# A change to a kernel

A Trainium2 kernel in raw Bass. Each change is traced through the code before it is run; then its result is given, and at the end why.

## The inputs

From the reference program:

~~~python
kernel_name = 'mk_vit_tower_postln_d1_tok_img768_r4_9e1d5a'
~~~

The reference program's inputs, by name, type and shape:

~~~text
x: float32 [16, 3, 64, 64]
L0_tok_W0: float32 [64, 48]
L0_tok_b0: float32 [64]
L0_tok_W1: float32 [64, 192]
L0_tok_b1: float32 [64]
L0_tok_W2: float32 [64, 768]
L0_tok_b2: float32 [64]
L0_tok_Wf: float32 [192, 192]
L0_tok_bf: float32 [192]
L0_tok_idx0: int32 [4096]
L0_tok_idx1: int32 [1024]
L0_tok_idx2: int32 [256]
L0_attn_Wq: float32 [192, 192]
L0_attn_Wk: float32 [192, 192]
L0_attn_Wv: float32 [192, 192]
L0_attn_Wo: float32 [192, 192]
L0_attn_Wg: float32 [192, 192]
L0_attn_lr_weight: float32 [12, 1, 192]
L0_attn_lr_bias: float32 [12, 1]
L0_attn_learnable_token_idx: float32 [16]
L0_attn_norm_weight: float32 [12, 16]
L0_attn_norm_bias: float32 [12, 16]
L0_attn_post_norm_weight: float32 [192]
L0_attn_post_norm_bias: float32 [192]
L0_attn_W1: float32 [12, 16, 64]
L0_attn_b1: float32 [12, 1, 64]
L0_attn_W2: float32 [12, 64, 16]
L0_attn_b2: float32 [12, 1, 16]
L0_ffn_w1: float32 [192, 96]
L0_ffn_b1: float32 [96]
L0_ffn_w2: float32 [96, 8]
L0_ffn_b2: float32 [8]
L0_ffn_down_w: float32 [8, 192, 256]
L0_ffn_down_b: float32 [8, 256]
L0_ffn_up_w: float32 [8, 256, 192]
L0_ffn_gamma: float32 [192]
L0_ffn_beta: float32 [192]
~~~

## The kernel

This version passes the check below. Parts that the changes do not touch are left out, as marked.

~~~python
import numpy as np
import concourse.bass as bass
from concourse import mybir
from contextlib import ExitStack
F32 = mybir.dt.float32
U32 = mybir.dt.uint32
ALU = mybir.AluOpType
ACT = mybir.ActivationFunctionType
AX = mybir.AxisListType.X
P = 128
B, T, W = 16, 256, 192
NH, D, F = 12, 16, 64
# ... lines 13 to 34 left out
def rsqrt(nc, step, own, y, a, x, var, eps, tag, scale=1.0):
    V = nc.vector
# ... lines 37 to 66 left out
def tokenizer(nc, A, hT, LR, ident):
# ... lines 68 to 81 left out
    with ExitStack() as ctx:
# ... lines 83 to 120 left out
        with nc.Block() as block:
# ... lines 122 to 237 left out
                    q = nc.tensor.transpose(pb[:, u * NH:(u + 1) * NH], LE[:, u * P:(u + 1) * P], ident[0:NH, 0:NH])
                q.then_inc(filled, 1)
            @block.scalar
            def _(act):
                def job(k, out, in_, func=ACT.Copy, **kw):
                    act.wait_ge(filled, k + 1)
                    nc.scalar.activation(out, in_, func, **kw).then_inc(act_emptied, 1)
                for k in range(4):
                    job(J_T1 + k, X1T[:, k // 2, (k % 2) * BANK:(k % 2 + 1) * BANK], bank[(J_T1 + k) % NBANK][0:K1, :])
                for k in range(4):
                    job(J_T2 + k, X2T[:, 2 * k:2 * k + 2, :].rearrange("p j n -> p (j n)"),
                        bank[(J_T2 + k) % NBANK][0:K2, :])
                x0 = X0T[:].rearrange("p (b t n) -> p b t n", b=B, t=2)
                for k in range(8):
                    job(J_T0 + k, x0[:, 4 * (k // 2):4 * (k // 2) + 4, k % 2, :],
                        bank[(J_T0 + k) % NBANK][0:K0, :].rearrange("p (b n) -> p b n", b=4))
                act.wait_ge(weights_loaded, 16 * 13)
                for k in range(8):
                    job(J_Y0 + k, YA[0:EMB, k * BANK:(k + 1) * BANK], bank[(J_Y0 + k) % NBANK][0:EMB, :],
                        ACT.Identity, bias=bias01[0:EMB, 0:1])
                for i in range(NS // 2):
                    if i >= 2:
                        act.wait_ge(h_stored[i % 2], 32 * (i // 2))
                    k = J_H + 3 * i
                    job(k, HA[:, i % 2, :], bank[k % NBANK][:, :])
                    job(k + 2, LE[:, i * BANK:(i + 1) * BANK], bank[(k + 2) % NBANK][0:NH, :], ACT.Exp, scale=-1.0)
            @block.vector
            def _(dve):
                dve.wait_ge(weights_loaded, 16 * 13)
                for k in range(2):
                    dve.wait_ge(filled, J_Y1 + k + 1)
                    nc.vector.tensor_scalar(Y1[EMB:P, 8 * k:8 * k + 8, 1:T1 + 1],
                                            bank[(J_Y1 + k) % NBANK][EMB:P, :].rearrange("p (b t) -> p b t", b=8),
                                            bias01[EMB:P, 0:1], None, ALU.add).then_inc(dve_emptied, 1)
                dve.wait_ge(filled, J_Y2 + 1)
                nc.vector.tensor_scalar(Y2[:, :, 1:T2 + 1],
                                        bank[J_Y2 % NBANK][0:EMB, 0:B * T2].rearrange("p (b t) -> p b t", b=B),
                                        bias2[:, 0:1], None, ALU.add).then_inc(dve_emptied, 1)
                for Y, rows, t in ((Y1, slice(EMB, P), T1), (Y2, slice(0, EMB), T2)):
                    if t == T1:
                        dve.wait_ge(dve_emptied, 3)
                    nc.vector.tensor_copy(Y[rows, :, 0:1], Y[rows, :, 1:2]).then_inc(padded, 1)
                    nc.vector.tensor_copy(Y[rows, :, t + 1:t + 2], Y[rows, :, t:t + 1]).then_inc(padded, 1)
                dve.wait_ge(padded, 4)
                nc.vector.tensor_tensor(D1[EMB:P], Y1[EMB:P, :, 1:T1 + 2], Y1[EMB:P, :, 0:T1 + 1],
                                        ALU.subtract).then_inc(padded, 1)
                nc.vector.tensor_tensor(D2[:], Y2[:, :, 1:T2 + 2], Y2[:, :, 0:T2 + 1], ALU.subtract).then_inc(padded, 1)
                dve.wait_ge(padded, 6)
                for Y, Df, rows, t, out in ((Y1, D1, slice(EMB, P), T1, YA), (Y2, D2, slice(0, EMB), T2, YB)):
                    R = T // t
                    o = out[rows, :].rearrange("p (b k r) -> p b k r", b=B, r=R)
                    for r in range(R):
                        w = (r + 0.5) / R - 0.5
                        first = 0 if w < 0 else 1
                        w = w + 1.0 if w < 0 else w
                        q = nc.vector.scalar_tensor_tensor(o[:, :, :, r], Df[rows, :, first:first + t], w,
                                                           Y[rows, :, first:first + t], ALU.mult, ALU.add)
                    q.then_inc(levels_done, 1)
                for i in range(NS // 2):
                    k = J_H + 3 * i + 1
                    if i >= 2:
                        dve.wait_ge(h_stored[i % 2], 32 * (i // 2))
                    dve.wait_ge(filled, k + 1)
                    nc.vector.tensor_copy(HB[0:WB, i % 2, :], bank[k % NBANK][0:WB, :]).then_inc(dve_emptied, 1)
                dve.wait_ge(filled, J_LR + 1)
                nc.vector.tensor_scalar(LR[:], bank[J_LR % NBANK][:, 0:NU * NH], float(D), float(D),
                                        ALU.mult, ALU.add).then_inc(lr_steps, 1)
                dve.wait_ge(lr_steps, 1)
                nc.vector.reciprocal(LR[:], LR[:]).then_inc(lr_steps, 1)
                dve.wait_ge(lr_steps, 2)
SPARE = 3
JOBS = [("attn", 4, "dve"), ("z2", 4, "dve"), ("kqT", 6, "act"), ("z2b", 4, "act"), ("w2", 2, "dve"), ("m1", 3, "dve"),
        ("w2T", 2, "act"), ("gT", 3, "act"), ("proj", 2, "act"), ("gx", 2, "dve"), ("z1", 2, "dve"),
        ("z1b", 2, "dve"), ("w1", 2, "dve"), ("xT", 2, "act"), ("xbT", 2, "act"), ("b1", 2, "dve")]
SLOTS = [f"{n}{i}" for n, k, _ in JOBS for i in range(k)]
READER = {f"{n}{i}": r for n, k, r in JOBS for i in range(k)}
NJ = len(SLOTS)
PADDED = SLOTS + [None] * (-NJ % 4)
NP = len(PADDED)
SLOT_OF = {s: i for i, s in enumerate(PADDED) if s}
# ... lines 318 to 327 stand in the diff
def count_of(engine, job):
    if engine == "act":
        return ACT_STEPS.index(job) + 1
    return DVE_STEPS.index(DVE_OF.get(job, job)) + 1
def scan(nc, A, hT, attn, q_dram, LR, ident):
    with ExitStack() as ctx:
        sb = lambda name, shape: ctx.enter_context(nc.sbuf_tensor(name, shape, F32))
        two = lambda name, shape: [sb(f"{name}_{i}", shape) for i in range(2)]
        sem = lambda name: ctx.enter_context(nc.semaphore(name))
        HD, HF, HP = NH * D, NH * F, NH * P
        block_mask = sb("block_mask", [P, P])
        neg_tril = sb("neg_tril", [P, P])
        neg_last = sb("neg_last", [P, P])
        tok = sb("tok", [P, MB])
        half_last = sb("half_last", [P, 2])
        recip = sb("recip", [P, MB])
        lnw, lnb, lnw2 = sb("lnw", [P, HD]), sb("lnb", [P, HD]), sb("lnw2", [P, HD])
        WqkvA, WqkvB = sb("WqkvA", [P, 3 * W]), sb("WqkvB", [WB, 3 * W])
        w2_small = sb("w2_small", [P, NH // 2, D])
        W1s = two("W1s", [P, HF])
        b1s = two("b1s", [P, HF])
        W2s = two("W2s", [P, HP // 2])
        W2T = two("W2T", [P, HF])
        b2s = two("b2s", [P, HD])
        hA, hB = two("hA", [P, P]), two("hB", [WB, P])
        QKV = sb("QKV", [P, 3 * W])
        K_bd, Q_bd = two("K_bd", [P, HP]), sb("Q_bd", [P, HP])
        KT, QT = sb("KT", [P, HP]), two("QT", [P, HP])
        M1T, M2T = two("M1T", [P, HP]), sb("M2T", [P, HP])
        target, tt = two("target", [P, HD]), sb("tt", [P, HD])
        x, x_sq, arg, th = sb("x", [P, HF]), sb("x_sq", [P, HF]), sb("arg", [P, HF]), sb("th", [P, HF])
        tmp, dg = sb("tmp", [P, HF]), sb("dg", [P, HF])
        X2 = two("X2", [P, HF])
        X2T, XbT = two("X2Tr", [P, HF]), sb("XbT", [P, HF])
        xb, X2b = sb("xb", [P, HF]), sb("X2b", [P, HF])
        Zm, Zb, b2_copy = sb("Zm", [P, HP]), sb("Zb", [P, HP]), sb("b2_copy", [P, HD])
        z, zc, zs, xh, g = sb("z", [P, HD]), sb("zc", [P, HD]), sb("zs", [P, HD]), sb("xh", [P, HD]), sb("g", [P, HD])
        st = sb("st", [P, 8, NH])
        G2, G2bd, GT = two("G2v", [P, HD]), two("G2bd", [P, HP]), sb("GT", [P, HP])
        G1 = sb("G1v", [P, HF])
        out = two("scan_out", [P, HD])
        bank = [ctx.enter_context(nc.psum_tensor(f"scan_bank{i}", [P, BANK], F32)) for i in range(NBANK)]
        consts_loaded, consts_made, state_made = sem("consts_loaded"), sem("consts_made"), sem("state_made")
        pe_filled, act_done, dve_done, pool_done = sem("pe_filled"), sem("act_done"), sem("dve_done"), sem("pool_done")
        h_loaded = [sem("h_loaded0"), sem("h_loaded1")]
        out_stored = [sem("out_stored0"), sem("out_stored1")]
        q_stored, first_projected, first_copied = sem("q_stored"), sem("first_projected"), sem("first_copied")
        done = {"act": act_done, "dve": dve_done}
        per = {"act": len(ACT_STEPS), "dve": len(DVE_STEPS), "pool": len(POOL_STEPS), "pe": NJ}
        class Step:
            def __init__(self, i, c):
                self.i, self.c = i, c
                self.n, self.u, self.p = c % 2, (c - 1) % 2, c % 2
            def at(self, each, k, back=0):
                const = each * (self.c - back) + k
                return const if isinstance(self.i, int) else self.i * (2 * each) + const
        def bank_of(s, job):
            return bank[(s.c * NP + SLOT_OF[job]) % NBANK]
        def act_at(s, name, back=0):
            return s.at(per["act"], ACT_STEPS.index(name) + 1, back)
        def dve_at(s, name, back=0):
            return s.at(per["dve"], DVE_STEPS.index(name) + 1, back)
        def pool_at(s, name, back=0):
            return s.at(per["pool"], POOL_STEPS.index(name) + 1, back)
        def pe_at(s, job, back=0):
            return s.at(NJ, SLOTS.index(job) + 1, back)
        def steps(eng, first, body, last, sign_off=None):
            first(Step(0, 0))
            with eng.Fori(0, NU // 2) as i:
                body(Step(i, 1))
                body(Step(i, 2))
            last(Step(0, NU + 1))
        head = lambda ap, h, n: ap[:, h * n:(h + 1) * n]
        SPLIT = [(0, 2, 4, 6), (1, 3, 5, 7), (8, 10), (9, 11)]
        PLACE = {h: n for n, h in enumerate(h for hs in SPLIT for h in hs)}
        rows_of = lambda h: slice(F * (h % 2), F * (h % 2) + F)
        heads4 = lambda ap: ap.rearrange("p (h n) -> p h n", n=P)
        def split_view(ap, k):
            part = ap[:, 0:8 * P] if k < 2 else ap[:, 8 * P:]
            return part.rearrange("p (h two n) -> p two h n", two=2, n=P)[:, k % 2]
# ... lines 408 to 411 left out
        with nc.Block() as block:
# ... lines 413 to 463 left out
            def _(pe):
# ... lines 465 to 512 left out
                def xT(s):
                    pe.wait_ge(dve_done, dve_at(s, "x2"))
                    transposes(s, "xT", 0, X2[s.n], range(4))
                    transposes(s, "xT", 1, X2[s.n], range(4, 6))
# ... lines 517 to 525 left out
                def attn2(s):
# ... lines 527 to 529 left out
                def z2b(s):
                    pe.wait_ge(dve_done, dve_at(s, "attn3"))
# ... lines 532 to 536 left out
                def w2(s):
                    for k, qs in enumerate((range(4), range(4, 6))):
                        pb = free(s, f"w2{k}")
                        for m, q2 in enumerate(qs):
                            for par in range(2):
                                h = 2 * q2 + par
                                q = nc.tensor.matmul(pb[rows_of(par), m * P:(m + 1) * P], head(X2[s.p], h, F),
# ... lines 544 to 547 left out
                def skip(s, a, b=None):
                    pe.wait_ge(pe_filled, s.at(NJ, SLOTS.index(a)))
                    pe.sem_inc(pe_filled, (SLOTS.index(b) if b else NJ) - SLOTS.index(a))
                def first(s):
                    skip(s, "attn0", "kqT0")
                    kq(s)
                    skip(s, "z2b0", "m10")
                    m1(s)
                    w2T(s)
                    skip(s, "gT0", "proj0")
                    proj(s)
                    skip(s, "gx0", "z10")
                    z1(s)
                    skip(s, "z1b0", "xT0")
                    xT(s)
                    xbT(s)
                    skip(s, "b10")
                def body(s):
                    attn2(s)
# ... lines 567 to 581 left out
                    pe.wait_ge(dve_done, dve_at(s, "gx1"))
# ... lines 583 to 594 left out
                def last(s):
                    attn2(s)
                    skip(s, "z20", "z2b0")
# ... lines 598 to 607 left out
            def _(act):
                def skip(s, a, b=None):
                    act.wait_ge(act_done, s.at(per["act"], ACT_STEPS.index(a)))
                    act.sem_inc(act_done, (ACT_STEPS.index(b) if b else len(ACT_STEPS)) - ACT_STEPS.index(a))
# ... lines 612 to 627 left out
                def first_layer(s):
                    proj(s)
                    act.wait_ge(dve_done, dve_at(s, "z11"))
                    nc.scalar.activation(x_sq[:], x[:], ACT.Square).then_inc(act_done, 1)
                    act.wait_ge(dve_done, dve_at(s, "arg"))
                    nc.scalar.activation(th[:], arg[:], ACT.Tanh, scale=GELU_C).then_inc(act_done, 1)
# ... lines 634 to 640 left out
                def first(s):
                    kq(s)
                    skip(s, "z2b0", "w2T0")
                    wide(s, "w2T", W2T[s.p])
                    skip(s, "gT0", "proj0")
                    first_layer(s)
                    skip(s, "gelu_b", "xT0")
# ... lines 648 to 660 left out
                def last(s):
                    skip(s, "kqT0", "z2b0")
# ... lines 663 to 670 left out
            def _(pool):
                TT = nc.gpsimd.tensor_tensor
                def skip(s, a, b=None):
                    pool.wait_ge(pool_done, s.at(per["pool"], POOL_STEPS.index(a)))
                    pool.sem_inc(pool_done, (POOL_STEPS.index(b) if b else len(POOL_STEPS)) - POOL_STEPS.index(a))
                def step(ins):
                    ins.then_inc(pool_done, 1)
                def masked(dst, src):
                    step(TT(dst[:].rearrange("p (h b d) -> p h b d", h=NH, b=BH),
                            bcast(src.rearrange("p (h d) -> p h d", h=NH), 2, BH),
                            bcast(block_mask[:].rearrange("p (b d) -> p b d", b=BH), 1, NH), ALU.mult))
                def inputs(s):
                    Q, K, V = (QKV[:, k * W:(k + 1) * W] for k in range(3))
                    masked(K_bd[s.n], K)
                    masked(Q_bd, Q)
                    step(TT(tt[:], K, V, ALU.subtract))
                    pool.wait_ge(pool_done, pool_at(s, "t0"))
                    step(TT(tt[:], tt[:], lnb[:], ALU.add))
                    pool.wait_ge(pool_done, pool_at(s, "t1"))
                    step(TT(target[s.n][:], tt[:], lnw[:], ALU.mult))
                def output(s):
                    pool.wait_ge(act_done, act_at(s, "z2b3"))
                    step(TT(Zb[:].rearrange("p (h n) -> p h n", n=P), Zb[:].rearrange("p (h n) -> p h n", n=P),
                            bcast(block_mask[:, :], 1, NH), ALU.mult))
                    by_image = Zb[:].rearrange("p (h b d) -> p h b d", h=NH, b=BH)
                    n = BH
                    for name in ("zb_mask", "zb_half", "zb_quarter"):
                        pool.wait_ge(pool_done, pool_at(s, name))
                        n //= 2
                        if n > 1:
                            step(TT(by_image[:, :, 0:n], by_image[:, :, 0:n], by_image[:, :, n:2 * n], ALU.add))
                        else:
                            step(TT(out[s.p][:].rearrange("p (h d) -> p h d", h=NH), by_image[:, :, 0], by_image[:, :, 1],
                                    ALU.add))
                    pool.wait_ge(pool_done, pool_at(s, "zb_fold"))
                    step(TT(out[s.p][:], out[s.p][:], b2_copy[:], ALU.add))
                def first(s):
                    pool.wait_ge(first_copied, 3)
                    inputs(s)
                    skip(s, "b2_copy")
                def body(s):
                    pool.wait_ge(act_done, act_at(s, "proj1", 1))
                    pool.wait_ge(pe_filled, pe_at(s, "w11", 1))
                    inputs(s)
                    step(nc.gpsimd.tensor_copy(b2_copy[:], b2s[s.p][:]))
                    pool.wait_ge(out_stored[s.p], s.i * 16 + 16)
                    output(s)
                def last(s):
                    skip(s, "k_bd", "b2_copy")
                    step(nc.gpsimd.tensor_copy(b2_copy[:], b2s[s.p][:]))
                    pool.wait_ge(out_stored[s.p], 16 * (NU // 2 + 1))
                    output(s)
                pool.wait_ge(consts_loaded, 16 * (14 + 2 * BH))
                steps(pool, first, body, last)
            @block.vector
            def _(dve):
                def skip(s, a, b=None):
                    dve.wait_ge(dve_done, s.at(per["dve"], DVE_STEPS.index(a)))
                    dve.sem_inc(dve_done, (DVE_STEPS.index(b) if b else len(DVE_STEPS)) - DVE_STEPS.index(a))
                def own(s, name):
                    dve.wait_ge(dve_done, dve_at(s, name))
                def step(ins):
                    ins.then_inc(dve_done, 1)
                V = nc.vector
                by_head = lambda ap: ap.rearrange("p (h d) -> p h d", h=NH)
                stat = lambda k: bcast(st[:, k, :], 2, D)
                def halves(s, job, emit):
                    for k, c in enumerate((slice(0, BANK), slice(BANK, HF))):
                        dve.wait_ge(pe_filled, pe_at(s, f"{job}{k}"))
                        step(emit(c, bank_of(s, f"{job}{k}")[:, 0:c.stop - c.start]))
                def attention(s, banks):
                    for k in banks:
                        dve.wait_ge(pe_filled, pe_at(s, f"attn{k}"))
                        n0 = PLACE[SPLIT[k][0]] * P
                        step(V.scalar_tensor_tensor(heads4(M2T[:, n0:n0 + len(SPLIT[k]) * P]),
                                                    split_bank(bank_of(s, f"attn{k}"), k), 1.0,
                                                    split_mask(neg_tril, k), ALU.add, ALU.mult))
                def diagonal(s, job, fold, dst, b2):
                    for k in range(4):
                        dve.wait_ge(pe_filled, pe_at(s, f"{job}{k}"))
                        step(V.tensor_tensor(split_view(Zm[:], k), split_bank(bank_of(s, f"{job}{k}"), k),
                                             split_mask(block_mask, k), ALU.mult))
                    own(s, f"{job}3")
                    step(V.tensor_reduce(z[:], Zm[:].rearrange("p (h b d) -> p h d b", h=NH, b=BH), AX, ALU.add))
                    own(s, fold)
                    step(V.tensor_tensor(dst, z[:], b2[:], ALU.add))
# ... lines 757 to 763 stand in the diff
                    skip(s, "w10")
                def m1(s):
                    for k in range(3):
                        dve.wait_ge(pe_filled, pe_at(s, f"m1{k}"))
                        step(V.scalar_tensor_tensor(heads4(M1T[s.n][:, k * BANK:(k + 1) * BANK]),
                                                    heads4(bank_of(s, f"m1{k}")[:, :]), 1.0,
                                                    bcast(neg_tril[:, :], 1, 4), ALU.add, ALU.mult))
                def first_layer(s):
                    halves(s, "z1", lambda c, pb: V.tensor_tensor(x[:, c], pb, b1s[s.n][:, c], ALU.add))
                    dve.wait_ge(act_done, act_at(s, "sq"))
                    step(V.tensor_scalar(tmp[:], x_sq[:], GELU_A, 1.0, ALU.mult, ALU.add))
                    own(s, "cube")
                    step(V.tensor_tensor(arg[:], tmp[:], x[:], ALU.mult))
                def x2(s):
                    dve.wait_ge(act_done, act_at(s, "tanh"))
                    step(V.scalar_tensor_tensor(X2[s.n][:], th[:], 1.0, x[:], ALU.add, ALU.mult))
                def body(s):
# ... lines 781 to 792 stand in the diff
                    own(s, "mean")
                    step(V.scalar_tensor_tensor(by_head(zc[:]), stat(0), -1.0 / D, by_head(z[:]), ALU.mult, ALU.add))
                    own(s, "center")
                    step(V.tensor_tensor(zs[:], zc[:], zc[:], ALU.mult))
                    own(s, "square")
                    step(V.tensor_reduce(st[:, 1, :], by_head(zs[:]), AX, ALU.add))
                    own(s, "var")
                    rsqrt(nc, step, lambda name: own(s, name), st[:, 2, :], st[:, 6, :], st[:, 7, :], st[:, 1, :],
                          D * EPS_INNER, "r_")
                    step(V.scalar_tensor_tensor(by_head(xh[:]), by_head(zc[:]), float(D) ** 0.5, stat(2), ALU.mult, ALU.mult))
                    own(s, "xhat")
                    step(V.tensor_tensor(zs[:], xh[:], lnw2[:], ALU.mult))
                    own(s, "gxh0")
                    dve.wait_ge(pool_done, pool_at(s, "t2", 1))
                    step(V.tensor_tensor(g[:], zs[:], target[s.u][:], ALU.add))
                    own(s, "gxh")
                    step(V.tensor_reduce(st[:, 3, :], by_head(g[:]), AX, ALU.add))
                    step(V.tensor_tensor(zs[:], g[:], xh[:], ALU.mult))
                    own(s, "gx_xh")
                    step(V.tensor_reduce(st[:, 4, :], by_head(zs[:]), AX, ALU.add))
                    unit = s.i * (2 * NH) + (s.c - 1) * NH
                    step(V.scalar_tensor_tensor(st[:, 5, :], st[:, 2, :], float(D) ** 0.5, LR[:, bass.ds(unit, NH)],
                                                ALU.mult, ALU.mult))
                    halves(s, "w2", lambda c, pb: V.scalar_tensor_tensor(
                        W2s[s.p][:, c], pb, half_last[:, 0:1], W2s[s.p][:, c], ALU.mult, ALU.add))
                    dve.wait_ge(pool_done, pool_at(s, "b2_copy"))
                    step(V.tensor_tensor(b2s[s.p][:], bank_of(s, "w21")[:, 2 * P:2 * P + HD], b2s[s.p][:], ALU.add))
                    own(s, "lr_rstd")
                    step(V.tensor_tensor(by_head(zc[:]), by_head(xh[:]), stat(4), ALU.mult))
                    step(V.scalar_tensor_tensor(by_head(g[:]), stat(3), -1.0 / D, by_head(g[:]), ALU.mult, ALU.add))
                    own(s, "sub1")
                    step(V.scalar_tensor_tensor(g[:], zc[:], -1.0 / D, g[:], ALU.mult, ALU.add))
                    own(s, "sub2")
                    step(V.tensor_tensor(by_head(G2[s.u][:]), by_head(g[:]), stat(5), ALU.mult))
                    own(s, "g2")
                    step(V.tensor_tensor(G2bd[s.u][:].rearrange("p (h b d) -> p h b d", h=NH, b=BH),
# ... lines 829 to 834 stand in the diff
                    halves(s, "z1b", lambda c, pb: V.tensor_tensor(xb[:, c], pb, b1s[s.u][:, c], ALU.add))
                    x2(s)
                    halves(s, "w1", lambda c, pb: V.scalar_tensor_tensor(
                        W1s[s.u][:, c], pb, half_last[:, 1:2], W1s[s.u][:, c], ALU.mult, ALU.add))
                    halves(s, "b1", lambda c, pb: V.tensor_tensor(b1s[s.u][:, c], pb, b1s[s.u][:, c], ALU.add))
                def last(s):
# ... lines 841 to 847 stand in the diff
                    ins.then_inc(consts_made, 1)
                    made[0] += 1
                    if wait:
                        dve.wait_ge(consts_made, made[0])
                make(V.tensor_tensor(tok[:], tok[:], recip[:], ALU.add))
                make(V.tensor_scalar(tok[:], tok[:], 0.0, None, ALU.max))
                make(V.scalar_tensor_tensor(neg_tril[:].rearrange("p (b k) -> p b k", b=BH),
                                            neg_tril[:].rearrange("p (b k) -> p b k", b=BH), -1.0,
                                            bcast(tok[:, :], 1, BH), ALU.mult, ALU.mult))
                make(V.tensor_scalar(half_last[:, 0:1], tok[:, MB - 1:MB], -0.5, None, ALU.mult))
                make(V.tensor_scalar(half_last[:, 1:2], tok[:, MB - 1:MB], -1.0, None, ALU.mult))
                V.tensor_scalar(neg_last[:], block_mask[:], half_last[:, 1:2], None, ALU.mult).then_inc(state_made, 1)
                for k in range(2):
                    V.tensor_copy(W2s[k][:].rearrange("p (q b d) -> p q b d", q=NH // 2, b=BH),
                                  bcast(w2_small[:], 2, BH)).then_inc(state_made, 1)
                V.tensor_tensor(lnw2[:], lnw[:], lnw[:], ALU.mult).then_inc(state_made, 1)
                for t in (X2T[1], xb, X2[1], G2bd[1], G2[1]):
                    V.memset(t[:], 0.0).then_inc(state_made, 1)
                dve.wait_ge(state_made, 9)
                steps(dve, first, body, last)
GU = 4
NG = NU // GU
def ln_steps(tag):
    return ([f"{tag}bn{j}" for j in range(GU)] + [f"{tag}{x}" for x in ("sum", "diff", "m2", "between", "var")] + rsqrt_steps(tag) + [f"{tag}shift"]
            + [f"{tag}norm{j}" for j in range(GU)])
HEADS = ["i_mean", "i_center", "i_var"] + rsqrt_steps("i_", True)
NORMED = ln_steps("o_") + ["weight", "bias"]
FINAL = ln_steps("h_")
TWO = ["0", "1"]
GPOOL = ["query_beta", "gate_weight", "gate_bias", "xhat", "scale", "attention"]
MDVE = ([f"y{e}_{j}" for e in range(E) for j in range(GU)] + ln_steps("m_")
        + ["gamma", "beta", "residual"] + ln_steps("f_"))
MPE = []
for _e in range(E + 1):
    if _e < E:
        MPE += [f"z{2 * _e}", f"z{2 * _e + 1}"]
    if _e > 0:
        MPE += [f"y{_e - 1}_0", f"y{_e - 1}_1"]
MACT = [f"z{c}" for c in range(EC)]
class Group:
    def __init__(self, i, c):
        self.i, self.c, self.par = i, c, c % 2
    def loads(self, each):
        return self.i * (16 * each) + 16 * each * (self.c // 2 + 1)
    def at(self, names, name, back=0):
        each = len(names)
        return self.i * (2 * each) + each * (self.c + 1 - back) + names.index(name) + 1
    def row(self, n, first=0):
        return bass.ds(self.i * (2 * GU * n) + (self.c * GU * n + first), GU * n)
def groups(eng, body):
    with eng.Fori(0, NG // 2) as i:
        body(Group(i, 0))
        body(Group(i, 1))
def staggered(eng, *parts):
    def round_(group, k=None):
        for delay, do in parts:
            if k is None or 0 <= k - delay < NG:
                do(group(delay))
    for k in (0, 1):
        round_(lambda delay: Group(0, k - delay), k)
    with eng.Fori(0, NG // 2 - 1) as i:
        for c in range(2):
            round_(lambda delay: Group(i, c + 2 - delay))
    for k in (NG, NG + 1):
        round_(lambda delay: Group(0, k - delay), k)
def layer_norm(nc, step, own, src, dst, stats, mv, rs, eps, tag):
    V = nc.vector
    for j in range(GU):
        step(V.bn_stats(stats[:, j, :], src(j)))
    own(f"{tag}bn{GU - 1}")
    mean2, diff, m2, var = (mv[:, k, :] for k in range(4))
    step(V.tensor_tensor(mean2, stats[:, :, 1], stats[:, :, 4], ALU.add))
    step(V.tensor_tensor(diff, stats[:, :, 1], stats[:, :, 4], ALU.subtract))
    step(V.tensor_tensor(m2, stats[:, :, 2], stats[:, :, 5], ALU.add))
    own(f"{tag}m2")
    step(V.scalar_tensor_tensor(diff, diff, 0.25, diff, ALU.mult, ALU.mult))
    own(f"{tag}between")
    step(V.scalar_tensor_tensor(var, m2, 1.0 / W, diff, ALU.mult, ALU.add))
    own(f"{tag}var")
    rsqrt(nc, step, own, rs[:, 0, :], rs[:, 1, :], rs[:, 2, :], var, eps, tag)
# ... lines 928 to 1130 left out
def experts(nc, A, out_dram, h2_dram, H2TA, H2TB):
    with ExitStack() as ctx:
# ... lines 1133 to 1153 left out
        pe_filled, act_done, dve_done = sem("m_pe_filled"), sem("m_act_done"), sem("m_dve_done")
        z_bank = lambda c: bank[c % 4]
        y_bank = lambda e, k: bank[4 + 2 * (e % 2) + k]
        with nc.Block() as block:
# ... lines 1158 to 1261 left out
            def _(dve):
# ... lines 1263 to 1274 left out
                link(V.tensor_tensor(ue(logit), ue(logit), c_(0), ALU.subtract))
# ... lines 1276 to 1379 left out
~~~

## The check

Each version is built for the chip and then run in the instruction-level simulator with its race detector on. The run must end, and the outputs must be finite and agree with the reference within bounds. A version can fail by a data race, a semaphore race, a deadlock, NaN or inf, wrong values, a read of memory that it has not written, or a refusal by the build. The simulator fills memory that was never written with NaN and refuses most reads of bytes that still belong to an earlier tile. The race detector takes semaphore waits and drains, with what follows from them, as order. Queue order serves between TensorE's matmuls and transposes, except in the row-tile case below; on another engine it does not order a compute instruction's write after an earlier compute instruction's read, whatever the distance. It also counts as data races, when nothing orders them, two engines on one PSUM bank and 32-partition quadrant, reads included; two matmuls from different row tiles of one tiling mode into one bank and quadrant; and two Pool instructions in which different Q7 cores both read or both write the same 16 partitions, the cores being counted from each operand's start partition. A wait on an engine's compute instruction covers its earlier compute instructions. Most reads of SBUF or PSUM bytes last written under another tensor's name are refused, padding included.

## Change 1, to the kernel above

~~~diff
--- before.py
+++ after.py
@@ -318,10 +318,10 @@
 PREV = previous_jobs([READER[s] if s else None for s in PADDED])
 ACT_STEPS = ([f"kqT{i}" for i in range(6)] + ["z2b0", "z2b1", "z2b2", "z2b3"]
              + ["w2T0", "w2T1", "gT0", "gT1", "gT2", "proj0", "proj1", "sq", "tanh", "gelu_b", "xT0", "xT1", "xbT0", "xbT1"])
-DVE_STEPS = (["attn0", "attn1", "da", "attn2", "attn3", "db", "dc", "dgelu"]
+DVE_STEPS = (["attn0", "attn1", "da", "attn2", "attn3"]
              + ["z20", "z21", "z22", "z23", "z2_fold", "z2_bias", "mean", "center", "square", "var"] + rsqrt_steps("r_")
              + ["xhat", "gxh0", "gxh", "s1", "gx_xh", "s2", "lr_rstd", "w20", "w21", "b2", "s2_xh", "sub1", "sub2", "g2", "g2_bd"]
-             + ["m10", "m11", "m12", "gx0", "gx1", "z10", "z11", "cube", "arg"]
+             + ["m10", "m11", "m12", "db", "dc", "dgelu", "gx0", "gx1", "z10", "z11", "cube", "arg"]
              + ["z1b0", "z1b1", "x2", "w10", "w11", "b10", "b11"])
 POOL_STEPS = ["k_bd", "q_bd", "t0", "t1", "t2", "b2_copy", "zb_mask", "zb_half", "zb_quarter", "zb_fold", "out"]
 DVE_OF = {"w21": "b2"}
@@ -757,7 +757,7 @@
                 def first(s):
                     skip(s, "attn0", "m10")
                     m1(s)
-                    skip(s, "gx0", "z10")
+                    skip(s, "db", "z10")
                     first_layer(s)
                     skip(s, "z1b0", "x2")
                     x2(s)
@@ -781,12 +781,6 @@
                     attention(s, (0, 1))
                     step(V.tensor_scalar(tmp[:], x_sq[:], GELU_D, GELU_C, ALU.mult, ALU.add))
                     attention(s, (2, 3))
-                    own(s, "da")
-                    step(V.scalar_tensor_tensor(tmp[:], th[:], 1.0, tmp[:], ALU.subtract, ALU.mult))
-                    own(s, "db")
-                    step(V.tensor_tensor(tmp[:], tmp[:], X2[s.u][:], ALU.mult))
-                    own(s, "dc")
-                    step(V.scalar_tensor_tensor(dg[:], th[:], 1.0, tmp[:], ALU.add, ALU.subtract))
                     diagonal(s, "z2", "z2_fold", z[:], b2s[s.u])
                     own(s, "z2_bias")
                     step(V.tensor_reduce(st[:, 0, :], by_head(z[:]), AX, ALU.add))
@@ -829,6 +823,12 @@
                                          bcast(by_head(G2[s.u][:]), 2, BH),
                                          bcast(block_mask[:].rearrange("p (b d) -> p b d", b=BH), 1, NH), ALU.mult))
                     m1(s)
+                    step(V.scalar_tensor_tensor(tmp[:], th[:], 1.0, tmp[:], ALU.subtract, ALU.mult))
+                    own(s, "db")
+                    step(V.tensor_tensor(tmp[:], tmp[:], X2[s.u][:], ALU.mult))
+                    own(s, "dc")
+                    step(V.scalar_tensor_tensor(dg[:], th[:], 1.0, tmp[:], ALU.add, ALU.subtract))
+                    own(s, "dgelu")
                     halves(s, "gx", lambda c, pb: V.scalar_tensor_tensor(G1[:, c], pb, 0.5, dg[:, c], ALU.mult, ALU.mult))
                     first_layer(s)
                     dve.wait_ge(act_done, act_at(s, "gelu_b", 1))
@@ -841,7 +841,7 @@
                     attention(s, (0, 1))
                     skip(s, "da", "attn2")
                     attention(s, (2, 3))
-                    skip(s, "db")
+                    skip(s, "z20")
                 dve.wait_ge(consts_loaded, 16 * (14 + 2 * BH))
                 made = [0]
                 def make(ins, wait=True):
~~~

### Trace

1. The diff, in order.
 - DVE_STEPS: "db", "dc", "dgelu" move from after "attn3" to between "m12" and "gx0". The length is the same. The semaphore is dve_done.
 - first: the skip before first_layer starts at "db" instead of "gx0".
 - body, removal: own "da", the tmp update, own "db", the tmp product with X2[s.u], own "dc", and the dg write go.
 - body, insertion: the three instructions return after m1(s), with own "db", "dc", and a new own "dgelu" before gx. own "da" does not return.
 - last: the final skip starts at "z20" instead of "db".

2. Does the list match emission order in body? Emission is attn0, attn1, da, attn2, attn3, then diagonal (z20..z2_bias), mean through g2_bd, m10..m12, db, dc, dgelu, gx0, gx1, z10, z11, cube, arg. The new list reads the same, so each own() names the increment of its own instruction.

3. first, Step(0,0). skip("attn0","m10") raises dve_done to index(m10). m1 adds 3, giving index(db). skip("db","z10") waits for s.at(each, index(db)), which is exactly that value, then adds index(z10) - index(db) = 5 for db, dc, dgelu, gx0, gx1. first_layer's z10 then lands on index(z10)+1. Had the skip stayed at "gx0", its wait would be 3 too high; the edit avoids that hang.

4. last. attn0 and attn1 give 2, skip("da","attn2") gives 3, attn2 and attn3 give 5. index(z20) is now 5, so skip("z20") waits for 5 and adds len - 5. Earlier index(db) was also 5. The total per step is unchanged, and the bases for c = 1, 2 and NU+1 stay aligned.

5. own "da" is gone: does db read tmp while da is still writing? The Trainium skill's Vector page says the DRAIN does not make a same-engine read-after-write safe, so a wait is needed. Between da and db stand own(s, "z23") inside diagonal, own "mean", and later own "g2". Each waits for a dve_done count above da's, and a wait on an instruction covers earlier ones. The tmp read and overwrite are ordered.

6. tmp over its longer life, da to dgelu. The instructions now between them write z, st, zc, zs, xh, g, W2s, b2s, G2, G2bd, M1T, Zm; rsqrt gets st rows 2, 6, 7, 1. None is tmp. The next writer is cube, `V.tensor_scalar(tmp[:], x_sq[:]...)`, after dgelu's read. A write after a read on Vector needs order too: the new own(s,"dgelu") precedes gx and hence cube. Closed there.

7. Can th be overwritten before the later reads? ACT writes th for step c after `act.wait_ge(dve_done, dve_at(s, "arg"))`. arg now follows db and dgelu in both program and count, so its wait covers their reads of th. At c = 1, th holds step 0's values, ordered before DVE by x2's wait on "tanh" in first. In a middle trip the previous body's x2 waits likewise. x_sq is not read by the moved three; da still reads it, and sq waits on z11.

8. X2[s.u], u = (c-1)%2. At c = 1 this is X2[0], written by first's x2. At c = 2 it is X2[1], written by x2 at c = 1. The current step's x2 writes X2[s.n], the other buffer, later on. The value dc reads is the same as before the move, and many own waits separate that write from dc.

9. dg: dgelu writes it, gx0 and gx1 read it. own "dgelu" gives read-after-write order. The previous step's gx reads are covered by this step's earlier own waits. In the first body trip nothing has read dg, and it is written whole before gx.

10. Neighbours. db directly follows m12, which writes M1T and reads PSUM; no shared bytes. In-place dc waits for db, dgelu waits for dc. All operands of the three are SBUF at partition 0, as before, so no new legality matter arises.

11. Other engines. PE waits seen use "x2", "attn3", "gx1"; these resolve by name. Could the later db block PE? Its only inputs are tmp and th, and dc adds X2, all already done, so no cycle arises. Bank release looks up DVE_STEPS through count_of, which follows the list; m12 and gx still appear in slot order. Lines 465-594 and 612-627 are left out, so a wait on "dgelu" used as a proxy there cannot be inspected.

12. Weighing: the counts agree in first, body and last, arithmetic is identical, and no race is found. The riskiest new access is cube's overwrite of tmp close behind dgelu, closed by `own(s, "dgelu")`; next is db reading tmp without own "da", closed by own(s, "z23"). The forecast is a pass.

Verdict before the run: it passes the check (chance of passing: 94 in 100).

### Result

The version passed the check.

## Why change 1 passed

A near version failed with a data race:

~~~text
RaceCondition: Single-core race (core 0)
READ(dg) without proper synchronization with prior op WRITE(dg) which is DVE instruction #109, but this READ is only synchronized with DVE instructions through #108.
Prior Instruction I-2508 : DVE TensorScalarPtr wait:S[dve_done]>=R[DVE_tmp_2505] out=[dt.float32@dg_set:[[768, 128], [1, 768]]] in=[dt.float32@th_set:[[768, 128], [1, 768]], 1, dt.float32@tmp_set:[[768, 128], [1, 768]]] op0=AluOpType.add reverse0=False op1=AluOpType.subtract reverse1=False apply_transpose=False is_tensor_scalar_addr=False is_scalar_tensor_tensor=True is_tensor_tensor_scan=False negate_second_output=False  update:S[dve_done]++1
[cut]
~~~

From that version to this one:

~~~diff
--- before.py
+++ after.py
@@ -829,4 +829,5 @@
                     own(s, "dc")
                     step(V.scalar_tensor_tensor(dg[:], th[:], 1.0, tmp[:], ALU.add, ALU.subtract))
+                    own(s, "dgelu")
                     halves(s, "gx", lambda c, pb: V.scalar_tensor_tensor(G1[:, c], pb, 0.5, dg[:, c], ALU.mult, ALU.mult))
                     first_layer(s)
~~~

The tightest new spot is the write of `dg` followed at once by its reader. `dgelu` now runs after `m1(s)`, and the next Vector instruction is gx0, which reads `dg[:, c]`. Only `own(s, "dgelu")` lies between them as a wait on that write. The wait on `pe_filled` inside `halves` concerns the matmul result.

The near version lacks that line. Its message names the write of `dg`, I-2508, DVE instruction #109, and says the read is synchronized only through #108. I-2508 itself waits on `dve_done`, in the code `own(s, "dc")`, which fits #108 being the dc step. The reader is likely gx0, since the message does not name it.

The rule comes from the message and from the Vector engine page: the drain does not make a same-engine read-after-write safe. Before the change, `diagonal` with its `own(s, "z23")` and many later waits stood between the write and gx, and each covers earlier instructions.

The new wait also orders the last read of `tmp` before cube overwrites it. At the front, the removed `own(s, "da")` is replaced in effect by the waits in `diagonal` and after it. The moved names in `DVE_STEPS` match emission, so each wait names its own instruction.

The trace in hindsight. The forecast was right, and by the right cause. Step 9 decided it: it names `own(s, "dgelu")` as the order between the write of `dg` and gx0 and gx1. Step 12 ranks cube's overwrite of `tmp` as riskiest; the same line orders that, but it was not needed there: cube waits on "sq", and the Scalar engine issues sq only after its wait on "z11", which covers dgelu. The near run reports the read of `dg`.

Step 6 is false in its list: "The instructions now between them write z, st, zc, zs, xh, g, W2s, b2s, G2, G2bd, M1T, Zm" leaves out M2T, which attn2 and attn3 write after da. It is not `tmp`, so the conclusion stands.

Step 11 rested partly on left-out PE and Scalar lines. Its range "Lines 465-594" is false: parts of it are printed, among them the waits on "x2", "attn3" and "gx1" that the step cites, while the Scalar lines 634 to 640 and 648 to 660 are left out as well. The pass settles for the simulator that no wait there fails; the chip was not run.

To carry over. When a producer on the Vector engine is moved down to sit directly before its consumer, check that a wait that covers that producer, or an explicit drain, stands between them, because the waits that used to cover it stay behind at the old place.
